# Modulated Mamba-2 mixer followed by a soft mixture-of-experts feed-forward layer

A Trainium2 kernel in raw Bass, and a series of changes to it. Each change is traced through the code, then its result is given.

The batches are split into two streams, j = 0 and 1, of `BP` = 2 batches each per pass, and every stream goes through `PASSES` = 2 passes of normalisation, projection, convolution, quadratic state-space mixing, output projection and soft routing to slots. Each engine runs its own program: SP moves data, PE does matmuls and transposes into eight PSUM banks (four per stream), ACT evacuates and applies table functions, DVE and Pool do the elementwise work and the roots. Within an engine, `pipeline` sorts the visits of both streams by a turn number. Between engines, `sem` gives one semaphore per stream, and `wait` computes its threshold as `it * n + k` from a declared count n per pass. After the passes come loops over expert pairs (`hidden`, `gelus`, `outputs`) and over batches (`combine` and the final stores).

## The inputs

The reference program's inputs, by name, type and shape:

~~~text
L0_attn_x: float32 [8, 256, 128]
L0_attn_norm_w: float32 [128]
L0_attn_in_proj_w: float32 [772, 128]
L0_attn_conv_w: float32 [256, 4]
L0_attn_conv_b: float32 [256]
L0_attn_A_log: float32 [4]
L0_attn_D: float32 [4]
L0_attn_dt_bias: float32 [4]
L0_attn_out_proj_w: float32 [128, 256]
L0_ffn_norm_gamma: float32 [128]
L0_ffn_slot_norm_gamma: float32 [128]
L0_ffn_slot_embeds: float32 [8, 64, 128]
L0_ffn_w1: float32 [8, 128, 512]
L0_ffn_b1: float32 [8, 512]
L0_ffn_w2: float32 [8, 512, 128]
L0_ffn_b2: float32 [8, 128]
L0_c: float32 [8, 128]
L0_wmod: float32 [128, 768]
~~~

## The kernel

This version passes the check below. Parts that the changes do not touch are left out, as marked.

~~~python
import concourse.bass as bass
from concourse import mybir
from contextlib import ExitStack
def kernel_body(
    nc: bass.Bass,
    x: bass.AP,
    norm_w: bass.AP,
    in_proj_w: bass.AP,
    conv_w: bass.AP,
    conv_b: bass.AP,
    A_log: bass.AP,
    D: bass.AP,
    dt_bias: bass.AP,
    out_proj_w: bass.AP,
    norm_gamma: bass.AP,
    slot_norm_gamma: bass.AP,
    slot_embeds: bass.AP,
    w1: bass.AP,
    b1: bass.AP,
    w2: bass.AP,
    b2: bass.AP,
    c: bass.AP,
    wmod: bass.AP,
    out: bass.AP,
):
    fp32, bf16, fp16 = mybir.dt.float32, mybir.dt.bfloat16, mybir.dt.float16
    ALU = mybir.AluOpType
    ACT = mybir.ActivationFunctionType
    AX = mybir.AxisListType
    B, L, DM = x.shape
    H = A_log.shape[0]
    DI = out_proj_w.shape[1]
    HD = DI // H
    TAPS = conv_w.shape[1]
    E, S, _ = slot_embeds.shape
    HID = w1.shape[2]
    P = 128
    CT = DI // P
    NT = L // P
    SL = E * S
    MT = SL // P
    HC = HID // P
    BP = 2
    TP = BP * NT
    W = BP * L
    LN_EPS, RMS_EPS, NORM_FLOOR = 1e-5, 1e-6, 1e-12
    ROWS = in_proj_w.shape[0]
    ROW_BLOCKS = ROWS // P
    Z0, X0, B0, C0 = 0, DI, 2 * DI, 2 * DI + P
    DT0 = 2 * DI + 2 * P
    ATANH = [1.0, 0.3333333366026371, 0.19999853165964765, 0.14296178997154504, 0.10853287900394966,
             0.1161216461223146]
    PART_ROW = 32
    ctx = ExitStack()
    with ctx:
        def sb(name, shape, dt=fp32):
            return ctx.enter_context(nc.sbuf_tensor(name, shape, dt))
        per_pass = {}
        def sem(name, count=1):
            per_pass[name] = count
            return name, [ctx.enter_context(nc.semaphore(f"{name}_{j}")) for j in range(2)]
        def wait(eng, s, j, it, k=None):
            name, sems = s
            n = per_pass[name]
            eng.wait_ge(sems[j], it * n + (n if k is None else k))
        def wait_before(eng, s, j, it):
            name, sems = s
            if it:
                eng.wait_ge(sems[j], it * per_pass[name])
# ... lines 70 to 100 left out
        RCB = RB2 + E
        RNW = RCB + CT
        RG, RSG = RNW + 1, RNW + 2
        VR = RSG + 1
# ... lines 105 to 116 left out
        def two(name, shape, dt=fp32):
            return [sb(f"{name}{j}", shape, dt) for j in range(2)]
# ... lines 119 to 131 left out
        BT = two("BT", [P, W])
        CTr = two("CTr", [P, W])
        dv = two("dv", [P, 8, TP * H])
        Q = two("Q", [P, TP, P], bf16)
# ... lines 136 to 149 left out
        bank = [ctx.enter_context(nc.psum_tensor(f"bank{i}", [P, 512], fp32)) for i in range(8)]
        s_c, s_vec, s_wmod, s_wmod_b, s_w, s_dt, s_wo, s_se, s_small = [
            ctx.enter_context(nc.semaphore(n))
            for n in ("s_c", "s_vec", "s_wmod", "s_wmod_b", "s_w", "s_dt", "s_wo", "s_se", "s_small")]
        s_pool = ctx.enter_context(nc.semaphore("s_pool"))
        s_pe0 = ctx.enter_context(nc.semaphore("s_pe0"))
        s_dve0 = ctx.enter_context(nc.semaphore("s_dve0"))
        s_act0 = ctx.enter_context(nc.semaphore("s_act0"))
        s_ready = ctx.enter_context(nc.semaphore("s_ready"))
        s_mod = ctx.enter_context(nc.semaphore("s_mod"))
        s_eo_ones = ctx.enter_context(nc.semaphore("s_eo_ones"))
        x_in = sem("x_in", 16)
        mods_in = sem("mods_in", 16 * BP)
        var_done = sem("var_done")
        root_done = sem("root_done", 2)
        h_done = sem("h_done")
        ms_done = sem("ms_done")
        basis_done = sem("basis_done", 2)
        xn_done = sem("xn_done")
        xnT_ps = sem("xnT_ps")
        xnT_done = sem("xnT_done")
        pool_own = sem("pool_own", 17)
        proj_ps = sem("proj_ps", 5)
        z_ps = sem("z_ps", 2)
        nabs_done = sem("nabs_done")
# ... lines 175 to 188 left out
        dtx_done = sem("dtx_done", 2)
        seg_ps = sem("seg_ps", 6)
        seg_done = sem("seg_done", 6)
        m_done = sem("m_done", 6)
        y_ps = sem("y_ps", 2)
        yg_done = sem("yg_done", 2)
        o_ps = sem("o_ps", 2)
        var2_done = sem("var2_done", 2)
        var_root_done = sem("var_root_done", 2)
        h2_done = sem("h2_done", 2)
        ms2_done = sem("ms2_done", 2)
        ms_root_done = sem("ms_root_done", 2)
        xn2_done = sem("xn2_done", 2)
        xn2T_ps = sem("xn2T_ps", 2)
        xn2T_done = sem("xn2T_done", 2)
        lt_ps = sem("lt_ps", 4)
        lt_done = sem("lt_done", 4)
        rshift_done = sem("rshift_done", 2)
        ls_ps = sem("ls_ps", 4)
# ... lines 208 to 214 left out
        slotsT_done = sem("slotsT_done", 2)
        STEPS = {"norm1": 2, "rest": 18}
        own_norm1 = sem("own_norm1", STEPS["norm1"])
        own_rest = sem("own_rest", STEPS["rest"])
        w1_sb = two("w1_sb", [P, HID])
        w2_sb = two("w2_sb", [P, HC, P])
        act_h = [zsT[0], zsT[1]], [xcT[0], xcT[1]]
        gate_bc = seg_e[0][:, 0:2, :].rearrange("p a (b d) -> p (a b) d", d=P)
        b2_bc = seg_e[0][:, 2, :].rearrange("p (m d) -> p m d", d=P)
        w1_in = sem("w1_in", 16)
        w2_in = sem("w2_in", 16)
        hid_ps = sem("hid_ps", HC)
        gelu_done = sem("gelu_done", HC)
        s_rows_bc = ctx.enter_context(nc.semaphore("s_rows_bc"))
        eo_sum = ctx.enter_context(nc.semaphore("eo_sum"))
        eo_ps = ctx.enter_context(nc.semaphore("eo_ps"))
        eo_done = ctx.enter_context(nc.semaphore("eo_done"))
        comb_out_ps = sem("comb_out_ps", NT)
        y_out = sem("y_out", NT)
        y_sent = sem("y_sent", 16 * NT)
        rden_done = ctx.enter_context(nc.semaphore("rden_done"))
        rden = two("rden", [P, NT])
        mod_dram = nc.dram_tensor("mod_dram", (B, 6 * P), fp32, kind="Internal").ap()
        PASSES = B // (2 * BP)
        EARLY = B - BP
        VV, NABS, EDT, U, U2, PP, DTH, WD = range(8)
        U4 = NABS
        POOL_VAR1, POOL_MS1, POOL_DT, POOL_BASIS, POOL_VAR, POOL_MS = 1, 2, 2, 13, 14, 16
        N_VEC, N_SMALL = 16 * 6, 16 * (3 + H)
        POOL_IDENT, POOL_IDENT_B, POOL_ALL = 2, 12, 16
        POOL_SE = POOL_ALL + 2
        PE_C, PE_MOD, PE_W, PE_VEC, PE_ROWS, PE_WO, PE_SE = 1, (2, 5), 3, 4, 6, 7, 8
        DVE_C, DVE_CS, DVE_VEC, DVE_G, DVE_ROWS, DVE_GATED = 1, 3, 4, 5, 6, 10
        ACT_TANH = 1
        ACT_WIN = ACT_TANH + 2
        ACT_SE = ACT_WIN + MT
        ACT_SE_UNIT = ACT_SE + 1
        ACT_SMALL = ACT_SE_UNIT + 1
        ACT_WO = ACT_SMALL + 1
        ACT_SN = ACT_WO + 1
        ACT_RSM = ACT_SN + 1
        def pipeline(eng, visits, once=()):
            todo = sorted([(turns[j + 2 * it], n, j, it) for n, (turns, _) in enumerate(visits)
                           for it in range(PASSES) for j in range(2)]
                          + [(turn, n, None, None) for n, (turn, _) in enumerate(once)])
            for _, n, j, it in todo:
                if j is None:
                    once[n][1]()
                    continue
                visits[n][1](j, it)
        def of_batch(bi):
            return slice(bi * NT, (bi + 1) * NT)
        def tile_cols(t, n=P):
            return slice(t * n, t * n + n)
        block = ctx.enter_context(nc.Block())
        @block.sync
        def _(sp):
            x_v = x.rearrange("b (n p) d -> p (b n) d", p=P)
            out_v = out.rearrange("b (n p) d -> p (b n) d", p=P)
            def load_x(j, it):
                sp.dma_start(xin[j][:, :, :], x_v[:, bass.ds(it * 2 * TP + j * TP, TP), :]).then_inc(x_in[1][j], 16)
            sp.dma_start(c_nat[:, :], c).then_inc(s_c, 16)
            load_x(0, 0)
# ... lines 278 to 303 left out
            def next_x(j, it):
                if it == 0:
                    return
                wait_before(sp, basis_done, j, it)
                load_x(j, it)
            def next_mods(j, it):
                if it == 0:
                    return
                wait_before(sp, h2_done, j, it)
                load_mods(j, it)
            def send_parts(j, it):
                wait(sp, ksm_done, j, it)
                if j == 1 and it == 0:
                    sp.wait_ge(s_act0, ACT_RSM)
                wait_before(sp, y_ps, j, it)
                sp.dma_start(rsm[j][0:3, :, :], ksm[j][PART_ROW:PART_ROW + 3 * H, :]).then_inc(rsm_in[1][j], 16)
            pipeline(sp, [((4, 3, 2, 5), next_x), ((6, 7, 8, 9), next_mods), ((0, 1, 10, 11), send_parts)])
            def load_w1(j, it):
                sp.dma_start(w1_sb[j][:, :], w1[bass.ds(it * 2 + j, 1), :, :].rearrange("o d h -> d (o h)")
                             ).then_inc(w1_in[1][j], 16)
            def load_w2(j, it):
                sp.dma_start(w2_sb[j][:, :, :],
                             w2[bass.ds(it * 2 + j, 1), :, :].rearrange("o (c p) d -> p (o c) d", p=P)
                             ).then_inc(w2_in[1][j], 16)
            for j in range(2):
                load_w1(j, 0)
            for j in range(2):
                load_w2(j, 0)
            wait(sp, slotsT_done, 0, PASSES - 1)
            sp.dma_start(gate_bc, mod_dram[:, 5 * P:6 * P].rearrange("(o b) d -> o b d", o=1).broadcast_to((P, B, P))
                         ).then_inc(s_rows_bc, 16)
            for e in range(2):
                sp.dma_start(b2_bc[e * S:(e + 1) * S, :, :],
                             b2.rearrange("(o m e) d -> o e m d", o=1, e=2)[:, e, :, :].broadcast_to((S, MT, P))
                             ).then_inc(s_rows_bc, 16)
            for it in range(E // 2 - 1):
                for j in range(2):
                    wait(sp, hid_ps, j, it)
                    load_w1(j, it + 1)
                sp.wait_ge(eo_ps, 2 * (it + 1))
                for j in range(2):
                    load_w2(j, it + 1)
            for it in range(B // 2):
                for j in range(2):
                    for n in range(NT):
                        wait(sp, y_out, j, it, n + 1)
                        t = (it * 2 + j) * NT + n
                        sp.dma_start(out_v[:, bass.ds(t, 1), :], x1tok[:, bass.ds(t, 1), :]).then_inc(y_sent[1][j], 16)
            for j in range(2):
                wait(sp, y_sent, j, B // 2 - 1)
        @block.gpsimd
        def _(pool):
# ... lines 356 to 377 left out
            def slot_roots():
                pool.wait_ge(s_act0, ACT_SE)
                nc.gpsimd.tensor_scalar(se_r[:, :], se_ss[:, :], NORM_FLOOR ** 2 / DM, None, ALU.max).then_inc(s_pool, 1)
                pool.wait_ge(s_pool, POOL_ALL + 1)
                nc.gpsimd.tensor_tensor(se_r[:, :], se_r[:, :], neg_half[:, 0:MT], ALU.pow).then_inc(s_pool, 1)
            def inverse_root(kind, done, at, ready, src, k, tiles):
                def visit(j, it):
                    wait(pool, done, j, it, k)
                    nc.gpsimd.tensor_scalar(root[j][:, tiles], src(j)[:, tiles],
                                            (LN_EPS, RMS_EPS, NORM_FLOOR ** 2 / DM)[kind], None,
                                            ALU.max if kind == 2 else ALU.add).then_inc(pool_own[1][j], 1)
                    wait(pool, pool_own, j, it, at)
                    nc.gpsimd.tensor_tensor(root[j][:, tiles], root[j][:, tiles], neg_half[:, tiles], ALU.pow
                                            ).then_inc(ready[1][j], 1)
                return visit
            def var_root(bi):
                return inverse_root(0, var2_done, POOL_VAR + bi, var_root_done, variances, bi + 1, of_batch(bi))
            def ms_root(bi):
                return inverse_root(2, ms2_done, POOL_MS + bi, ms_root_done, mean_squares, bi + 1, of_batch(bi))
            def add_basis(j, it):
                wait(pool, h_done, j, it)
                wait(pool, mods_in, j, it)
                for bi in range(BP):
# ... lines 401 to 405 left out
                nc.gpsimd.tensor_tensor(basis[j][:, :, :], basis[j][:, :, :], xin[j][:, :, :], ALU.add
                                        ).then_inc(basis_done[1][j], 1)
            variances = lambda j: mv[j][:, :, 1]
            mean_squares = lambda j: ms[j][:, :]
            def gate_weights(j, it):
                if it == 0:
                    pool.wait_ge(s_act0, ACT_WO)
                wait_before(pool, o_ps, j, it)
                for bi in range(BP):
                    q = nc.gpsimd.tensor_tensor(wo_gated[j][:, bi, :, :], woT[:, :, :],
                                                mods_bc[j][:, bi, 2, :].unsqueeze(1).broadcast_to((P, CT, P)), ALU.mult)
                q.then_inc(basis_done[1][j], 1)
            def softplus(j, it):
                d = dv[j]
# ... lines 420 to 460 left out
        def _(pe):
            def mm(o, lhsT, rhs, start=True, stop=True):
                return nc.tensor.matmul(o, lhsT, rhs, start=start, stop=stop)
# ... lines 464 to 470 left out
            def first_mods(j):
                o = bank[5 + j][:, :].rearrange("p (b m d) -> p b m d", b=BP, m=2)
                for bi in range(BP):
                    b = j * BP + bi
                    nc.tensor.matmul(o[:, bi, :, :].rearrange("p m d -> p (m d)"), cs[:, b:b + 1].broadcast_to((P, P)),
                                     wmod_sb[:, 0:2 * P], start=bi == 0, stop=False, skip_group_check=True)
                nc.tensor.matmul(o[:, :, 1, :], one.broadcast_to((P, P)), one.unsqueeze(1).broadcast_to((P, BP, P)),
                                 start=False, stop=True, skip_group_check=True).then_inc(s_pe0, 1)
# ... lines 479 to 514 left out
                def visit(j, it):
                    wait(pe, xn2_done, j, it, bi + 1)
                    for n in range(NT):
                        q = nc.tensor.transpose(bank[4 * j + bi][:, L + n * P:L + (n + 1) * P],
                                                xn2tok[j][:, bi * NT + n, 0:P], ident[:, :])
                    q.then_inc(xn2T_ps[1][j], 1)
# ... lines 521 to 534 left out
            def project2(j, it):
                wait(pe, nabs_done, j, it)
                mm(bank[4 * j + 3][:, :], winT[:, C0:C0 + P], xnT[j][:, :]).then_inc(proj_ps[1][j], 1)
                wait(pe, xbc_done, j, it, 3)
                mm(bank[4 * j + 2][:, :], winT[:, Z0:Z0 + P], xnT[j][:, :]).then_inc(z_ps[1][j], 1)
            def project3(j, it):
                wait(pe, xbc_done, j, it, 4)
                mm(bank[4 * j + 3][:, :], winT[:, Z0 + P:Z0 + 2 * P], xnT[j][:, :]).then_inc(z_ps[1][j], 1)
            def scores(j, it):
                wait(pe, xbc_done, j, it)
                for bi in range(BP):
# ... lines 546 to 548 left out
                    mm(o[:, 0:L], BT[j][:, t0:t0 + P], CTr[j][:, t0:t0 + L])
                    mm(o[:, L:L + P], BT[j][:, t0 + P:t0 + L], CTr[j][:, t0 + P:t0 + L]).then_inc(g_ps[1][j], 1)
            def running_sums(j, it):
                wait(pe, w_done, j, it)
# ... lines 553 to 556 left out
                o4 = o[:, 0:TP * H].rearrange("p (b n h) -> p b n h", b=BP, n=NT)
                mm(o4[:, :, 1, :], ones_sq[:, :], w4[:, :, 0, :], start=False).then_inc(cum_ps[1][j], 1)
            def part_rows(j, it):
                wait(pe, parts_done, j, it)
# ... lines 561 to 574 left out
            def segment(f):
                def visit(j, it):
# ... lines 577 to 583 left out
                    if f >= 2:
                        wait(pe, seg_done, j, it, f - 1)
                    if g < 2:
                        mm(o[:, :], ksm[j][:, bi * L:bi * L + P],
# ... lines 588 to 596 left out
            def y_of(bi):
                def visit(j, it):
                    wait(pe, dtx_done, j, it, bi + 1)
                    if it == 0:
                        pe.wait_ge(s_act0, ACT_SMALL)
                    for k in range(CT):
                        nc.tensor.matmul(bank[4 * j + bi][:, k * L:(k + 1) * L], diag_d[:, k, :],
# ... lines 604 to 617 left out
            def project_out(bi):
                def visit(j, it):
                    wait(pe, yg_done, j, it, bi + 1)
                    wait(pe, basis_done, j, it)
                    for n in range(NT):
                        t = bi * NT + n
                        for k in range(CT):
                            q = mm(bank[4 * j + bi][:, tile_cols(n)], xhT[j][:, k, tile_cols(t)], wo_gated[j][:, bi, k, :],
                                   start=k == 0, stop=k == CT - 1)
                    q.then_inc(o_ps[1][j], 1)
                return visit
            def by_token(j, bi, n):
                return bank[4 * j + (2, 0)[bi] + n]
            def by_slot(j, bi, n):
                return bank[4 * j + (0, 2)[bi] + n]
            def logits(bi):
                def visit(j, it):
                    wait(pe, xn2T_done, j, it, bi + 1)
                    if bi:
                        wait(pe, comb_done, j, it, 2)
                    else:
                        wait(pe, seg_done, j, it)
                    for n in range(NT):
                        mm(by_token(j, bi, n)[:, :], xn2T[j][:, tile_cols(bi * NT + n)],
                           snT[:, :]).then_inc(lt_ps[1][j], 1)
                return visit
            def t_logits(bi):
                def visit(j, it):
                    if bi:
                        wait(pe, slotsT_done, j, it, bi)
                    else:
                        wait(pe, xn2T_done, j, it, 2)
                    wait(pe, lt_done, j, it, 2 * bi + 2)
                    for m in range(MT):
                        o = by_slot(j, bi, m // 2)
                        for n in range(NT):
                            at = (m % 2) * L + n * P
                            q = nc.tensor.matmul(o[:, at:at + P], lt_sb[j][:, n, tile_cols(m)], ident[:, :],
                                                 is_transpose=True, start=at == 0, stop=at == 512 - P,
                                                 skip_group_check=True)
                        if m % 2:
                            q.then_inc(ls_ps[1][j], 1)
                return visit
# ... lines 661 to 678 left out
            def fill_slots(bi):
                def visit(j, it):
                    wait(pe, disp_done, j, it, 2 * bi + 2)
                    for m in range(MT):
                        o = by_token(j, bi, m // 2)[:, (m % 2) * (P + 1):(m % 2 + 1) * (P + 1)]
                        for n in range(NT):
                            q = mm(o, e_disp[j][:, n, tile_cols(m)], xn2tok[j][:, bi * NT + n, :],
                                   start=n == 0, stop=n == NT - 1)
                        if m % 2:
                            q.then_inc(slots_ps[1][j], 1)
                return visit
            def t_slots(bi):
                def visit(j, it):
                    wait(pe, slots_done, j, it, bi + 1)
                    wait(pe, comb_done, j, it, 2 * bi + 2)
                    for m in range(MT):
                        q = nc.tensor.transpose(bank[4 * j + 2][:, tile_cols(m)], slots[j][:, m, :], ident[:, :])
                    q.then_inc(slotsT_ps[1][j], 1)
                return visit
# ... lines 698 to 701 left out
                      ((24, 32, 84, 92), y_of(0)), ((27, 33, 87, 93), segment(4)), ((29, 34, 88, 94), segment(5)),
                      ((30, 36, 90, 96), project_out(0)), ((35, 38, 95, 98), y_of(1)),
                      ((37, 39, 97, 99), project_out(1)), ((40, 44, 100, 103), t_xn2(0)),
                      ((41, 45, 101, 105), logits(0)), ((42, 47, 102, 106), t_xn2(1)),
                      ((43, 48, 104, 108), t_logits(0)), ((46, 50, 107, 110), shifts(0)),
                      ((49, 52, 109, 113), fill_slots(0)), ((51, 54, 111, 115), logits(1)),
                      ((53, 56, 112, 116), t_slots(0)), ((55, 58, 114, 118), t_logits(1)),
                      ((57, 60, 117, 120), shifts(1)), ((59, 63, 119, 121), fill_slots(1)),
                      ((62, 67, 122, 123), t_slots(1))]
            def early_hidden():
                wait(pe, slotsT_done, 0, PASSES - 1)
                wait(pe, slotsT_done, 1, 0)
                wait(pe, w1_in, 0, 0)
                for k in range(HC):
                    nc.tensor.matmul(bank[k][:, 0:EARLY * S], w1_sb[0][:, tile_cols(k)],
                                     slotsT[:, 0, 0:EARLY, :].rearrange("p b s -> p (b s)"),
                                     start=True, stop=False, skip_group_check=True)
            pipeline(pe, visits, once=[(0, lambda: first_mods(1)), (1, mod_products), (3, t_wo), (5, t_slot_embeds),
                                       (124, early_hidden)])
            for j in range(2):
                wait(pe, slotsT_done, j, PASSES - 1)
            def hidden(it):
                for j in range(2):
                    wait(pe, w1_in, j, it)
                    b0 = EARLY if it == 0 and j == 0 else 0
                    for k in range(HC):
                        if j == 0:
                            wait_before(pe, gelu_done, 1, it)
                        else:
                            wait(pe, gelu_done, 0, it, k + 1)
                        nc.tensor.matmul(bank[k][:, b0 * S:], w1_sb[j][:, tile_cols(k)],
                                         slotsT[:, it * 2 + j, b0:, :].rearrange("p b s -> p (b s)"),
                                         start=b0 == 0, stop=True, skip_group_check=True).then_inc(hid_ps[1][j], 1)
            def outputs(it):
                if it >= 2:
                    pe.wait_ge(eo_done, 2 * (it - 1))
                for g in range(2):
                    o = bank[4 + 2 * (it % 2) + g]
                    for k in range(HC):
                        if g == 0:
                            for j in range(2):
                                wait(pe, w2_in, j, it)
                                wait(pe, gelu_done, j, it, k + 1)
                        for b in range(4):
                            for j in range(2):
                                at = (4 * g + b) * S
                                q = nc.tensor.matmul(o[j * S:(j + 1) * S, tile_cols(b)],
                                                     act_h[j][k // 2][:, k % 2, at:at + S], w2_sb[j][:, k, :],
                                                     start=k == 0 and b == 0, stop=k == HC - 1,
                                                     skip_group_check=True)
                    q.then_inc(eo_ps, 1)
            for it in range(E // 2):
                hidden(it)
                outputs(it)
            def combine(b):
                j, it = b % 2, b // 2
                for n in range(NT):
# ... lines 759 to 763 left out
            for b in range(B):
                if b % 4 == 0:
                    pe.wait_ge(eo_done, E - 1 + b // 4)
                wait_before(pe, y_out, b % 2, b // 2)
                combine(b)
        @block.scalar
        def _(act):
            A = nc.scalar.activation
            act.dma_start(wmod_sb[:, 0:2 * P], wmod[:, 0:2 * P]).then_inc(s_wmod, 16)
            nc.scalar.preload_act_table(ACT.Exp)
            act.wait_ge(s_dve0, DVE_C)
            A(cs_t[:, :], cT[:, :], ACT.Tanh, scale=0.5).then_inc(s_act0, 1)
            act.dma_start(dt_nat[:, :], in_proj_w[DT0:ROWS, :]).then_inc(s_dt, 16)
            vecs = [
# ... lines 778 to 784 left out
            for r0, n, src in vecs:
                act.dma_start(vec_nat[r0:r0 + n, :], src).then_inc(s_vec, 16)
            def rsm_rows(j):
                act.wait_ge(s_pool, POOL_ALL)
                return A(rsm[j][:, :, :], blk[:, 1, :].unsqueeze(2).broadcast_to((P, H, W)), ACT.Copy)
            rsm_rows(0)
            def slot_squares():
                act.wait_ge(s_se, 16)
                for m in range(MT):
                    A(se_sq[:, :], se_nat[:, m, :], ACT.Square, scale=float(DM) ** -0.5,
                      accum_out=se_ss[:, m:m + 1]).then_inc(s_act0, 1)
                    act.wait_ge(s_act0, ACT_SE - MT + m + 1)
            def scale_win():
                act.wait_ge(s_dve0, DVE_VEC)
                act.wait_ge(s_pe0, PE_W)
                w = vecT[:, RNW:RNW + 1]
                A(winT[:, 0:512], bank[1][:, :], ACT.Identity, scale=w).then_inc(s_act0, 1)
                A(winT[:, 512:ROWS], bank[2][:, 0:ROWS - 512], ACT.Identity, scale=w).then_inc(s_act0, 1)
            def unit_slots():
                act.wait_ge(s_pool, POOL_SE)
                for m in range(MT):
                    q = A(se_nat[:, m, :], se_nat[:, m, :], ACT.Identity, scale=se_r[:, m:m + 1])
                q.then_inc(s_act0, 1)
            def copy_wo():
                act.wait_ge(s_pe0, PE_WO)
                A(woT[:, :, :], bank[7][:, 0:CT * P].rearrange("p (k d) -> p k d", k=CT), ACT.Copy).then_inc(s_act0, 1)
            def copy_sn():
                act.wait_ge(s_dve0, DVE_G)
                act.wait_ge(s_pe0, PE_SE)
                A(snT[:, :], bank[4][:, :], ACT.Identity, scale=g_all[:, :]).then_inc(s_act0, 1)
            def small_rows():
                act.wait_ge(s_small, N_SMALL)
                A(expA_t[:, :], expA_row[:, :], ACT.Exp)
                for k in range(CT):
                    q = A(diag_d[:, k, :], ident[:, :], ACT.Identity, scale=d_col[:, k:k + 1])
                q.then_inc(s_act0, 1)
            def mods(j, it, bi):
                return bass.ds(it * 2 * BP + j * BP + bi, 1)
# ... lines 823 to 827 left out
            def mean_squares1(j, it):
                wait(act, h_done, j, it)
                squares(j, xntok[j], range(TP)).then_inc(ms_done[1][j], 1)
            def mean_squares2(bi):
                def visit(j, it):
                    wait(act, h2_done, j, it, bi + 1)
                    squares(j, xn2tok[j], range(bi * NT, (bi + 1) * NT)).then_inc(ms2_done[1][j], 1)
                return visit
            def copy_xnT(j, it):
                wait(act, xnT_ps, j, it)
                A(xnT[j][:, :], bank[4 * j + 3][:, :], ACT.Copy).then_inc(xnT_done[1][j], 1)
            def copy_xn2T(bi):
                def visit(j, it):
                    wait(act, xn2T_ps, j, it, bi + 1)
                    A(xn2T[j][:, bi * L:(bi + 1) * L], bank[4 * j + bi][:, L:2 * L], ACT.Copy
                      ).then_inc(xn2T_done[1][j], 1)
                return visit
            def first_tap(j, it):
# ... lines 846 to 849 left out
                wait(act, proj_ps, j, it, 4)
                A(BT[j][:, :], bank[4 * j + 2][:, :], ACT.Copy).then_inc(xbc_done[1][j], 1)
            def exp_dt(j, it):
                wait(act, nabs_done, j, it)
                A(dv[j][:, EDT, :], dv[j][:, NABS, :], ACT.Exp).then_inc(edt_done[1][j], 1)
            def copy_c(j, it):
                wait(act, proj_ps, j, it, 5)
                A(CTr[j][:, :], bank[4 * j + 3][:, :], ACT.Copy).then_inc(xbc_done[1][j], 1)
            def silu_z(k):
                def visit(j, it):
                    wait(act, z_ps, j, it, k + 1)
                    A(zsT[j][:, k, :], bank[4 * j + 2 + k][:, :], ACT.Silu).then_inc(silu_done[1][j], 1)
                return visit
            def silu_x(k):
                def visit(j, it):
                    wait(act, conv_done, j, it, k + 1)
                    A(xhT[j][:, k, :], xcT[j][:, k, :], ACT.Silu).then_inc(silu_done[1][j], 1)
                return visit
# ... lines 868 to 872 left out
            def copy_parts(j, it):
                wait(act, parts_ps, j, it)
                A(ksm[j][:, :], bank[4 * j + 2][:, :].bitcast(bf16)[:, 0:W], ACT.Copy).then_inc(ksm_done[1][j], 1)
            def decay(f):
                def visit(j, it):
                    wait(act, seg_ps, j, it, f + 1)
                    if f >= 3:
                        wait(act, m_done, j, it, f - 2)
                    A(seg_e[j][:, f % 3, :], bank[4 * j + 2 + f % 2][:, :], ACT.Exp).then_inc(seg_done[1][j], 1)
                return visit
            def copy_logits(bi):
                def visit(j, it):
                    for n in range(NT):
                        wait(act, lt_ps, j, it, 2 * bi + n + 1)
                        A(lt_sb[j][:, n, :], bank[4 * j + (2, 0)[bi] + n][:, :], ACT.Copy).then_inc(lt_done[1][j], 1)
                return visit
            def exps(bi):
                def visit(j, it):
                    for n in range(NT):
                        wait(act, shift_ps, j, it, 4 * bi + n + 1)
                        A(e_disp[j][:, n, :], bank[4 * j + (2, 0)[bi] + n][:, :], ACT.Exp).then_inc(disp_done[1][j], 1)
                    for m2 in range(2):
                        wait(act, shift_ps, j, it, 4 * bi + NT + m2 + 1)
                        A(combT[:, mods(j, it, bi), 2 * m2:2 * m2 + 2, :].rearrange("p b m t -> p (b m t)"),
                          bank[4 * j + (0, 2)[bi] + m2][:, :], ACT.Exp).then_inc(comb_done[1][j], 1)
                return visit
            def copy_slotsT(bi):
                def visit(j, it):
                    wait(act, slotsT_ps, j, it, bi + 1)
                    A(slotsT[:, :, mods(j, it, bi), :].rearrange("p e b s -> p e (b s)"),
                      bank[4 * j + 2][:, :].rearrange("p (e s) -> p e s", e=E),
                      ACT.Identity, scale=vecT[:, RG:RG + 1]).then_inc(slotsT_done[1][j], 1)
                return visit
            visits = [((0, 6, 53, 56), mean_squares1), ((3, 12, 61, 65), copy_xnT), ((7, 14, 63, 68), exp_dt),
                      ((8, 15, 64, 69), first_tap), ((9, 17, 66, 73), copy_c), ((16, 22, 70, 76), silu_z(0)),
                      ((18, 24, 71, 78), silu_z(1)), ((19, 25, 72, 79), silu_x(0)), ((20, 26, 74, 80), silu_x(1)),
                      ((21, 29, 75, 83), copy_scores), ((23, 31, 77, 85), copy_parts), ((27, 33, 81, 87), decay(0)),
                      ((28, 34, 82, 88), decay(1)), ((30, 35, 84, 89), decay(2)), ((32, 38, 86, 92), decay(3)),
                      ((36, 39, 90, 93), decay(4)), ((37, 40, 91, 94), decay(5)),
                      ((41, 42, 95, 98), mean_squares2(0)), ((43, 47, 96, 101), mean_squares2(1)),
                      ((44, 48, 97, 102), copy_xn2T(0)), ((45, 49, 99, 103), copy_logits(0)),
                      ((46, 50, 100, 104), copy_xn2T(1)), ((51, 52, 105, 106), exps(0)),
                      ((54, 57, 107, 109), copy_logits(1)), ((55, 58, 108, 110), copy_slotsT(0)),
                      ((59, 60, 111, 112), exps(1)), ((62, 67, 113, 114), copy_slotsT(1))]
            pipeline(act, visits, once=[(1, scale_win), (2, slot_squares), (4, unit_slots), (5, small_rows),
                                        (10, copy_wo), (11, copy_sn), (13, lambda: rsm_rows(1).then_inc(s_act0, 1))])
            def gelus(it):
                for j in range(2):
                    for k in range(HC):
                        wait(act, hid_ps, j, it, k + 1)
                        if it:
                            act.wait_ge(eo_ps, 2 * it)
                        A(act_h[j][k // 2][:, k % 2, :], bank[k][:, :], ACT.Gelu,
                          bias=vecT[:, bass.ds(it * 2 * HC + (RB1 + j * HC + k), 1)]).then_inc(gelu_done[1][j], 1)
            for it in range(E // 2):
                gelus(it)
        @block.vector
        def _(dve):
            V = nc.vector
            n0 = [0]
            def step0(q):
                n0[0] += 1
                q.then_inc(s_dve0, 1)
                dve.wait_ge(s_dve0, n0[0])
            dve.wait_ge(s_pe0, PE_C)
            step0(V.tensor_copy(cT[:, :], bank[0][:, P:P + B]))
            assert n0[0] == DVE_C
            dve.wait_ge(s_act0, ACT_TANH)
            step0(V.scalar_tensor_tensor(cs[:, :], cs_t[:, :], 1.0, cT[:, :], ALU.add, ALU.mult))
            step0(V.tensor_scalar(cs[:, :], cs[:, :], 0.5, None, ALU.mult))
            assert n0[0] == DVE_CS
            done = [{own_norm1[0]: 0, own_rest[0]: 0} for _ in range(2)]
            def step(j, it, q, own=own_rest):
                name, sems = own
                done[j][name] = done[j][name] % per_pass[name] + 1
                q.then_inc(sems[j], 1)
                wait(dve, own, j, it, done[j][name])
            def x1_tile(j, it, t, n=1):
                return x1tok[:, bass.ds(it * 2 * TP + (j * TP + t), n), :]
# ... lines 952 to 966 left out
                def visit(j, it):
                    statistics_of(j, it, 1, range(bi * NT, (bi + 1) * NT), own_rest, var2_done)
                    wait(dve, var2_done, j, it, bi + 1)
                    wait(dve, mods_in, j, it)
                    centre(j, it, 1, [bi], own_rest)
# ... lines 972 to 1018 left out
            def modulate1(j, it):
                wait(dve, root_done, j, it, 1)
                modulation(j, it, 0, range(BP)).then_inc(h_done[1][j], 1)
            def modulate2(bi):
                def visit(j, it):
                    wait(dve, var_root_done, j, it, bi + 1)
                    modulation(j, it, 1, [bi]).then_inc(h2_done[1][j], 1)
                return visit
            def unit1(j, it):
# ... lines 1028 to 1031 left out
                def visit(j, it):
                    wait(dve, ms_root_done, j, it, bi + 1)
                    V.tensor_tensor(xn2tok[j][:, of_batch(bi), 0:P], hh[j][:, of_batch(bi), :],
                                    root[j][:, of_batch(bi)].unsqueeze(2).broadcast_to((P, NT, P)), ALU.mult
                                    ).then_inc(xn2_done[1][j], 1)
# ... lines 1037 to 1076 left out
                            chains[n] = None
                            continue
                        if q is not None:
                            done[j][name] = done[j][name] % per_pass[name] + 1
                            last[n] = done[j][name]
                            q.then_inc(sems[j], 1)
            def parts(j, it):
                wait(dve, cum_ps, j, it)
                cum = bank[4 * j + 2][:, 0:TP * H].rearrange("p (t h) -> p t h", h=H)
                r = dv[j][:, PP, :].rearrange("p (t h) -> p t h", h=H)
                def part(i):
                    return Q[j][:, :, PART_ROW + i * H:PART_ROW + (i + 1) * H]
                step(j, it, V.tensor_copy(part(0), cum))
                step(j, it, V.tensor_tensor(r, cum, part(0), ALU.subtract))
                step(j, it, V.tensor_copy(part(1), r))
                step(j, it, V.tensor_tensor(r, r, part(1), ALU.subtract))
                V.tensor_copy(part(2), r).then_inc(parts_done[1][j], 1)
            def dt_times_x(j, it):
                for bi in range(BP):
# ... lines 1096 to 1101 left out
            def weigh(f):
                def visit(j, it):
                    bi, g = divmod(f, 3)
                    wait(dve, seg_done, j, it, f + 1)
                    if f >= 3:
                        wait(dve, y_ps, j, it, 1)
                    if g < 2:
                        n, s = 2, gm[j][:, bi, 0:2, :].rearrange("p n t -> p (n t)")
                    else:
                        n, s = H, gm[j][:, bi, 2, :]
                    w = 512 // n
                    V.tensor_tensor(seg_m[j][:, g, :].rearrange("p (h t) -> p h t", h=n),
                                    seg_e[j][:, g, :].rearrange("p (h t) -> p h t", h=n),
                                    s.unsqueeze(1).broadcast_to((P, n, w)), ALU.mult).then_inc(m_done[1][j], 1)
                return visit
            def gate(bi):
                def visit(j, it):
                    wait(dve, y_ps, j, it, bi + 1)
                    v = (slice(None), slice(None), slice(bi * L, (bi + 1) * L))
                    V.tensor_tensor(xhT[j][v], bank[4 * j + bi][:, :].rearrange("p (k t) -> p k t", k=CT), zsT[j][v],
                                    ALU.mult).then_inc(yg_done[1][j], 1)
                return visit
            def x1(bi):
                def visit(j, it):
                    wait(dve, basis_done, j, it, 1)
                    wait(dve, o_ps, j, it, bi + 1)
                    step(j, it, V.tensor_tensor(x1_tile(j, it, bi * NT, NT),
                                                bank[4 * j + bi][:, 0:L].rearrange("p (t d) -> p t d", t=NT),
                                                basis[j][:, of_batch(bi), :], ALU.add))
                return visit
            def token_max(bi):
                def visit(j, it):
                    wait(dve, lt_done, j, it, 2 * bi + 2)
                    with nc.allow_low_precision("the shift of a softmax"):
                        V.reduce_max(rshift[j][:, :], lt_sb[j][:, :, :], AX.X).then_inc(rshift_done[1][j], 1)
                return visit
            def slot_max(bi):
                def visit(j, it):
                    for m2 in range(2):
                        wait(dve, ls_ps, j, it, 2 * bi + m2 + 1)
                        with nc.allow_low_precision("the shift of a softmax"):
                            q = V.reduce_max(cshift[j][:, 2 * m2:2 * m2 + 2],
                                             bank[4 * j + (0, 2)[bi] + m2][:, :].rearrange("p (m t) -> p m t", m=2), AX.X)
                    q.then_inc(cshift_done[1][j], 1)
                return visit
            def norm_slots(bi):
                def visit(j, it):
                    ps = [bank[4 * j + (2, 0)[bi] + m2][:, 0:2 * (P + 1)].rearrange("p (m d) -> p m d", m=2) for m2 in range(2)]
                    for m2 in range(2):
                        wait(dve, slots_ps, j, it, 2 * bi + m2 + 1)
                        q = V.reciprocal(rcs[j][:, 2 * m2:2 * m2 + 2], ps[m2][:, :, P])
                    step(j, it, q)
                    for m2 in range(2):
                        q = V.tensor_tensor(slots[j][:, 2 * m2:2 * m2 + 2, :], ps[m2][:, :, 0:P],
                                            rcs[j][:, 2 * m2:2 * m2 + 2].unsqueeze(2).broadcast_to((P, 2, P)), ALU.mult)
                    q.then_inc(slots_done[1][j], 1)
# ... lines 1158 to 1180 left out
            for it in range(B // 2):
                for j in range(2):
                    for n in range(NT):
# ... lines 1184 to 1188 left out
                        V.scalar_tensor_tensor(x1tok[:, t, :], ps[:, 0:P], rden[j][:, n:n + 1],
                                               x1tok[:, t, :], ALU.mult, ALU.add).then_inc(y_out[1][j], 1)
_INS = ["L0_attn_x", "L0_attn_norm_w", "L0_attn_in_proj_w", "L0_attn_conv_w", "L0_attn_conv_b", "L0_attn_A_log",
        "L0_attn_D", "L0_attn_dt_bias", "L0_attn_out_proj_w", "L0_ffn_norm_gamma", "L0_ffn_slot_norm_gamma",
        "L0_ffn_slot_embeds", "L0_ffn_w1", "L0_ffn_b1", "L0_ffn_w2", "L0_ffn_b2", "L0_c", "L0_wmod"]
def kernel(**inputs):
# ... lines 1195 to 1200 left out
    for name in _INS:
        a = _np.ascontiguousarray(inputs[name])
        arrays[f"in_{name}_dram"] = a
        args.append(nc.dram_tensor(f"in_{name}_dram", a.shape, _mybir.dt.from_np(a.dtype), kind="ExternalInput").ap())
    shape = inputs["L0_attn_x"].shape
    args.append(nc.dram_tensor("out_0_dram", shape, _mybir.dt.float32, kind="ExternalOutput").ap())
# ... lines 1207 to 1210 left out
~~~

## The check

Each version is built for the chip and then run in the instruction-level simulator with its race detector on. The run must end, and the outputs must be finite and agree with the reference within bounds. A version can fail by a data race (a PSUM bank conflict among them), a semaphore race, a deadlock, NaN or inf, wrong values, a read of memory that it has not written, or a refusal by the build. The simulator fills memory that was never written with NaN and refuses most reads of bytes that still belong to an earlier tile.

## Change 1, to the kernel above

This one passes the check and is taken as given; a later change starts from it.

~~~diff
--- before.py
+++ after.py
@@ -221,6 +221,12 @@
         act_h = [zsT[0], zsT[1]], [xcT[0], xcT[1]]
         gate_bc = seg_e[0][:, 0:2, :].rearrange("p a (b d) -> p (a b) d", d=P)
         b2_bc = seg_e[0][:, 2, :].rearrange("p (m d) -> p m d", d=P)
+        AHEAD, AHEAD_B = 2, B // 2
+        w1_ahead = [t[:, :, :].rearrange("p t d -> p (t d)") for t in xntok]
+        pre = [t[:, :, :].rearrange("p t d -> p (t d)") for t in xin], [t[:, :] for t in xnT]
+        w1_ahead_in = sem("w1_ahead_in", 16)
+        pre_ps = sem("pre_ps", HC // 2)
+        pre_done = sem("pre_done", HC // 2)
         w1_in = sem("w1_in", 16)
         w2_in = sem("w2_in", 16)
         hid_ps = sem("hid_ps", HC)
~~~

## Change 2, on top of change 1

~~~diff
--- before.py
+++ after.py
@@ -332,6 +332,10 @@
                              w2[bass.ds(it * 2 + j, 1), :, :].rearrange("o (c p) d -> p (o c) d", p=P)
                              ).then_inc(w2_in[1][j], 16)
             for j in range(2):
+                wait(sp, xnT_ps, j, PASSES - 1)
+                sp.dma_start(w1_ahead[j], w1[AHEAD + j:AHEAD + j + 1, :, :].rearrange("o d h -> d (o h)")
+                             ).then_inc(w1_ahead_in[1][j], 16)
+            for j in range(2):
                 load_w1(j, 0)
             for j in range(2):
                 load_w2(j, 0)
@@ -643,6 +647,8 @@
                         wait(pe, comb_done, j, it, 2)
                     else:
                         wait(pe, seg_done, j, it)
+                        if it == PASSES - 1:
+                            wait(pe, pre_done, j, 0)
                     for n in range(NT):
                         mm(by_token(j, bi, n)[:, :], xn2T[j][:, tile_cols(bi * NT + n)],
                            snT[:, :]).then_inc(lt_ps[1][j], 1)
@@ -714,6 +720,18 @@
                       ((53, 56, 112, 116), t_slots(0)), ((55, 58, 114, 118), t_logits(1)),
                       ((57, 60, 117, 120), shifts(1)), ((59, 63, 119, 121), fill_slots(1)),
                       ((62, 67, 122, 123), t_slots(1))]
+            def ahead_hidden(j):
+                def visit():
+                    wait(pe, seg_done, j, PASSES - 1)
+                    for i in range(2):
+                        wait(pe, slotsT_done, i, 0)
+                    wait(pe, w1_ahead_in, j, 0)
+                    for k in range(HC):
+                        q = mm(bank[4 * j + 2 + k // 2][:, tile_cols(k % 2, AHEAD_B * S)], w1_ahead[j][:, tile_cols(k)],
+                               slotsT[:, AHEAD + j, 0:AHEAD_B, :].rearrange("p b s -> p (b s)"))
+                        if k % 2:
+                            q.then_inc(pre_ps[1][j], 1)
+                return visit
             def early_hidden():
                 wait(pe, slotsT_done, 0, PASSES - 1)
                 wait(pe, slotsT_done, 1, 0)
@@ -723,13 +741,14 @@
                                      slotsT[:, 0, 0:EARLY, :].rearrange("p b s -> p (b s)"),
                                      start=True, stop=False, skip_group_check=True)
             pipeline(pe, visits, once=[(0, lambda: first_mods(1)), (1, mod_products), (3, t_wo), (5, t_slot_embeds),
-                                       (124, early_hidden)])
+                                       (100.5, ahead_hidden(0)), (104.5, ahead_hidden(1)), (124, early_hidden)])
             for j in range(2):
                 wait(pe, slotsT_done, j, PASSES - 1)
             def hidden(it):
                 for j in range(2):
                     wait(pe, w1_in, j, it)
-                    b0 = EARLY if it == 0 and j == 0 else 0
+                    e = it * 2 + j
+                    b0 = EARLY if e == 0 else AHEAD_B if e in (AHEAD, AHEAD + 1) else 0
                     for k in range(HC):
                         if j == 0:
                             wait_before(pe, gelu_done, 1, it)
@@ -737,7 +756,7 @@
                             wait(pe, gelu_done, 0, it, k + 1)
                         nc.tensor.matmul(bank[k][:, b0 * S:], w1_sb[j][:, tile_cols(k)],
                                          slotsT[:, it * 2 + j, b0:, :].rearrange("p b s -> p (b s)"),
-                                         start=b0 == 0, stop=True, skip_group_check=True).then_inc(hid_ps[1][j], 1)
+                                         start=e > 0, stop=True, skip_group_check=True).then_inc(hid_ps[1][j], 1)
             def outputs(it):
                 if it >= 2:
                     pe.wait_ge(eo_done, 2 * (it - 1))
@@ -909,6 +928,14 @@
                       bank[4 * j + 2][:, :].rearrange("p (e s) -> p e s", e=E),
                       ACT.Identity, scale=vecT[:, RG:RG + 1]).then_inc(slotsT_done[1][j], 1)
                 return visit
+            def copy_ahead(j):
+                def visit():
+                    for n in range(HC // 2):
+                        wait(act, pre_ps, j, 0, n + 1)
+                        if j == 0:
+                            wait(act, basis_done, n, PASSES - 1)
+                        A(pre[j][n], bank[4 * j + 2 + n][:, :], ACT.Copy).then_inc(pre_done[1][j], 1)
+                return visit
             visits = [((0, 6, 53, 56), mean_squares1), ((3, 12, 61, 65), copy_xnT), ((7, 14, 63, 68), exp_dt),
                       ((8, 15, 64, 69), first_tap), ((9, 17, 66, 73), copy_c), ((16, 22, 70, 76), silu_z(0)),
                       ((18, 24, 71, 78), silu_z(1)), ((19, 25, 72, 79), silu_x(0)), ((20, 26, 74, 80), silu_x(1)),
@@ -921,15 +948,21 @@
                       ((54, 57, 107, 109), copy_logits(1)), ((55, 58, 108, 110), copy_slotsT(0)),
                       ((59, 60, 111, 112), exps(1)), ((62, 67, 113, 114), copy_slotsT(1))]
             pipeline(act, visits, once=[(1, scale_win), (2, slot_squares), (4, unit_slots), (5, small_rows),
-                                        (10, copy_wo), (11, copy_sn), (13, lambda: rsm_rows(1).then_inc(s_act0, 1))])
+                                        (10, copy_wo), (11, copy_sn), (13, lambda: rsm_rows(1).then_inc(s_act0, 1)),
+                                        (97.5, copy_ahead(0)), (101.5, copy_ahead(1))])
             def gelus(it):
                 for j in range(2):
+                    e = it * 2 + j
+                    b1_of = [vecT[:, RB1 + e * HC + k:RB1 + e * HC + k + 1] for k in range(HC)]
                     for k in range(HC):
-                        wait(act, hid_ps, j, it, k + 1)
+                        o, at = act_h[j][k // 2][:, k % 2, :], 0
                         if it:
                             act.wait_ge(eo_ps, 2 * it)
-                        A(act_h[j][k // 2][:, k % 2, :], bank[k][:, :], ACT.Gelu,
-                          bias=vecT[:, bass.ds(it * 2 * HC + (RB1 + j * HC + k), 1)]).then_inc(gelu_done[1][j], 1)
+                        if e in (AHEAD, AHEAD + 1):
+                            at = AHEAD_B * S
+                            A(o[:, 0:at], pre[j][k // 2][:, tile_cols(k % 2, at)], ACT.Gelu, bias=b1_of[k])
+                        wait(act, hid_ps, j, it, k + 1)
+                        A(o[:, at:], bank[k][:, at:], ACT.Gelu, bias=b1_of[k]).then_inc(gelu_done[1][j], 1)
             for it in range(E // 2):
                 gelus(it)
         @block.vector
@@ -1089,7 +1122,7 @@
             def parts(j, it):
                 wait(dve, cum_ps, j, it)
                 cum = bank[4 * j + 2][:, 0:TP * H].rearrange("p (t h) -> p t h", h=H)
-                r = dv[j][:, PP, :].rearrange("p (t h) -> p t h", h=H)
+                r = bank[4 * j + 2][:, TP * H:2 * TP * H].rearrange("p (t h) -> p t h", h=H)
                 def part(i):
                     return Q[j][:, :, PART_ROW + i * H:PART_ROW + (i + 1) * H]
                 step(j, it, V.tensor_copy(part(0), cum))
~~~

The change computes part of experts `AHEAD` and `AHEAD + 1`'s hidden layer during the last pass, parks it in `pre`, and moves `r` in `parts` to PSUM. Two things are to be checked: whether `w1_ahead`, `pre` and banks `4 * j + 2` and `4 * j + 3` are free when written, and whether PE and ACT reach `ahead_hidden` and `copy_ahead` without waiting on each other in a cycle.

SP loads `w1_ahead[j]`, a view of `xntok[j]`, after `wait(sp, xnT_ps, j, PASSES - 1)`, the count of the last pass's transposes. `copy_ahead(0)` writes `xin[n]` after 4 counts of `basis_done[n]`, past the Pool add that reads it. `copy_ahead(1)` writes `xnT` after ACT's `silu_z(1)` at turns 71 and 78, which waited for `project3`. `seg_done` at 12 means that ACT has read banks `4 * j + 2` and `4 * j + 3`; `logits(0)`, their next writer, waits for `pre_done`. `r` shares the bank of `cum`, one PSUM input per instruction, before `parts_done`. All are free.

ACT's `copy_xn2T(0)` at 97 and 102 already waits for PE turns 100 and 103. `ahead_hidden(0)` at 100.5 adds waits on ACT turns 91, 67 and 62 and on SP's load, behind ACT turn 85. `ahead_hidden(1)` at 104.5 follows `t_logits(0)`, which needs ACT turns 99 and 100, before `copy_ahead(1)` at 101.5. The `basis_done` wait in `copy_ahead(0)` asks for the counts that `project_out(0)` already waited for at PE turns 90 and 96. No awaited visit stands behind its waiter, so no cycle forms.

Verdict: it passes the check.

Result: the version passed the check.

## Change 3, on top of change 2

~~~diff
--- before.py
+++ after.py
@@ -741,7 +741,7 @@
                                      slotsT[:, 0, 0:EARLY, :].rearrange("p b s -> p (b s)"),
                                      start=True, stop=False, skip_group_check=True)
             pipeline(pe, visits, once=[(0, lambda: first_mods(1)), (1, mod_products), (3, t_wo), (5, t_slot_embeds),
-                                       (100.5, ahead_hidden(0)), (104.5, ahead_hidden(1)), (124, early_hidden)])
+                                       (124, early_hidden)])
             for j in range(2):
                 wait(pe, slotsT_done, j, PASSES - 1)
             def hidden(it):
~~~

The change removes both `ahead_hidden` entries from the PE pipeline's `once` list and leaves `copy_ahead`, the `pre_done` wait in `logits` and the `pre` reads in `gelus` in place. Two things are to be checked: whether every `pre_ps` count that `copy_ahead` waits for is still produced by some instruction, and whether the `pre_done` wait in `logits` can still be met on the last pass.

`copy_ahead` is the waiter on `pre_ps`, and the line that raises it is `q.then_inc(pre_ps[1][j], 1)` inside `ahead_hidden`. That function is still defined but no longer listed, so both `pre_ps` semaphores stay at 0. ACT still carries `(97.5, copy_ahead(0))`, whose first step is `wait(act, pre_ps, j, 0, n + 1)` with n = 0, a wait for 1. ACT stops there, and its visits from turn 98 on are not reached.

`pre_done` is raised only by the two copies in `copy_ahead`, behind that wait, so it stays at 0. On PE, `logits(0)` for j = 0 on pass 1 stands at turn 101 and waits for `pre_done[0]` at `HC // 2` = 2. PE stops as well and produces no further logits or slots.

The other engines starve behind these two. `slotsT_done[0]` keeps the 2 counts of pass 0, and SP's `wait(sp, slotsT_done, 0, PASSES - 1)` needs 4. No engine holds the missing increment, and the run deadlocks.

Verdict: it deadlocks.

Result: the version deadlocked.

~~~text
DeadlockException: Deadlock detected!
simulate(): machine quiescent with 37 timeline(s) still parked — deadlock:
  core 0 I-103: parked on SemWait { wait: SyncWait { sync_type: semaphore, id: 224, ant_name: Some("slotsT_done_0"), wait_mode: sem_ge_imm, wait_value: Some(4), wait_reg: None }, receive_overhead_ns: 0 }
  core 0 I-1076: parked on DeviceAcquire { device: Engine { engine: PE, component: WAIT_STAGE }, role: OTHER, parts: DeviceParts { mask: 65535, mode: 0 } }
  core 0 I-1076: parked on SemWait { wait: SyncWait { sync_type: semaphore, id: 234, ant_name: Some("pre_done_0"), wait_mode: sem_ge_imm, wait_value: Some(2), wait_reg: None }, receive_overhead_ns: 29 }
  core 0 I-1077: parked on DeviceAcquire { device: Engine { engine: PE, component: WAIT_STAGE }, role: OTHER, parts: DeviceParts { mask: 65535, mode: 0 } }
[cut]
~~~

## Change 4, to the kernel above

~~~diff
--- before.py
+++ after.py
@@ -230,8 +230,8 @@
         eo_ps = ctx.enter_context(nc.semaphore("eo_ps"))
         eo_done = ctx.enter_context(nc.semaphore("eo_done"))
         comb_out_ps = sem("comb_out_ps", NT)
-        y_out = sem("y_out", NT)
-        y_sent = sem("y_sent", 16 * NT)
+        y_out = sem("y_out")
+        y_sent = sem("y_sent", 16)
         rden_done = ctx.enter_context(nc.semaphore("rden_done"))
         rden = two("rden", [P, NT])
         mod_dram = nc.dram_tensor("mod_dram", (B, 6 * P), fp32, kind="Internal").ap()
~~~

The change lowers the declared per-round counts of `y_out` from `NT` to 1 and of `y_sent` from `16 * NT` to 16, leaving their increments and waits as they are. Two things are to be checked: whether each `y_out` wait before a store from `x1tok` still covers that tile's final vector write, and whether the closing `y_sent` wait still covers every output DMA.

`wait` asks for `it * n + k`, with n the declared count, while the DVE still adds one count to `y_out[j]` for each of the NT = 2 tiles of a batch. SP's wait for a tile is now `it + n + 1`. At `it` = 1, n = 0, j = 0 that is 2, which batch 0 alone supplies, so the store of batch 2's first tile is not behind its vector write. The closing `y_sent` wait is for 3 * 16 + 16 = 64, while eight DMAs add 128. Neither place holds.

A third user of the count breaks earlier. `wait_before(pe, y_out, b % 2, b // 2)` asks for 1 at b = 2, so PE may start `combine(2)` on stream 0's PSUM after batch 0's first tile, while the DVE's second `scalar_tensor_tensor` still reads `ps`. The Trainium skill's page "PSUM — Partial Sum Buffer" calls two engines in one bank and quadrant a collision. SP reaches `it` = 1 only after `y_out[1]` is 2, so the PSUM conflict is met first.

Verdict: it fails with a data race.

Result: the version failed with a data race.

~~~text
PsumBankConflict: PSUM bank conflict (core 0): PE WRITE(bank1) and the earlier DVE READ(bank1) both use PSUM bank 1, partitions 0-31, and nothing orders them: the earlier instruction is DVE instruction #336 and engine PE is only synchronized with DVE instructions through #334. Two engines may not access one 2048-byte PSUM bank within the same 32-partition quadrant at the same time, reads included and whether or not their bytes overlap (here partitions 0-127 on DVE and 0-127 on PE): the bank is one single-ported RAM per partition and the hardware does not arbitrate. On trn2 the NEFF runs to completion and NRT reports TRAINIUM_NC_ERROR_TYPE_PSUM_COLLISION (NRT_EXEC_COMPLETED_WITH_ERR, code 1004), a colliding read can return corrupted data and a colliding Activation or DVE write is mostly dropped; measured for every pairing of a PE write, an Activation read or write and a DVE read or write in one block, clean across quadrants and across banks. Order the two with a semaphore wait, or put them on different banks. (neuron-cc's scheduler fences such pairs, in a pass concourse does not run; Tile serializes the accesses to each PSUM bank.)
[cut]
~~~

## Change 5, to the kernel above

~~~diff
--- before.py
+++ after.py
@@ -162,7 +162,7 @@
         mods_in = sem("mods_in", 16 * BP)
         var_done = sem("var_done")
         root_done = sem("root_done", 2)
-        h_done = sem("h_done")
+        h_done = sem("h_done", TP)
         ms_done = sem("ms_done")
         basis_done = sem("basis_done", 2)
         xn_done = sem("xn_done")
@@ -195,7 +195,7 @@
         o_ps = sem("o_ps", 2)
         var2_done = sem("var2_done", 2)
         var_root_done = sem("var_root_done", 2)
-        h2_done = sem("h2_done", 2)
+        h2_done = sem("h2_done", TP)
         ms2_done = sem("ms2_done", 2)
         ms_root_done = sem("ms_root_done", 2)
         xn2_done = sem("xn2_done", 2)
~~~

The change raises the declared per-pass counts of `h_done` and `h2_done` to `TP`, leaving the printed increments in `modulate1` and `modulate2` alone. Two things are to be checked: whether `h_done` receives `TP` increments per pass, so that `mean_squares1` and `add_basis` can proceed, and whether `h2_done` receives enough for the later-pass thresholds in `mean_squares2` and `next_mods`.

`modulate1` ends in one `.then_inc(h_done[1][j], 1)`, so `h_done[j]` gains 1 per pass and 2 over both passes. `mean_squares1` and `add_basis` give no k, so on pass 0 they now wait for `TP` = 4. `mean_squares1` for j = 0 has turn 0, the first visit of ACT's pipeline, and ACT stops there with the count at 1. No `ms_done` follows, so the Pool has no mean squares to take roots of. SP's `send_parts` at turn 0 waits for `ksm_done`, which ACT's `copy_parts` would raise at turn 23; `next_x` for pass 1 stands behind it at turn 2. Even a second `modulate1` would bring the count only to 2, so the wait for 4 cannot be met.

`modulate2` gives `h2_done[j]` 2 counts per pass. On pass 1 `mean_squares2` would wait for 5 and 6 against a total of 4, and `next_mods` for 4 where pass 0 supplies 2. That is a second fault, but its ACT visits begin at turn 95, behind turn 0. The run deadlocks at `h_done[0]`.

Verdict: it deadlocks.

Result: the version deadlocked.

~~~text
DeadlockException: Deadlock detected!
simulate(): machine quiescent with 41 timeline(s) still parked — deadlock:
  core 0 I-1738: parked on DeviceAcquire { device: Engine { engine: Activation, component: WAIT_STAGE }, role: OTHER, parts: DeviceParts { mask: 65535, mode: 0 } }
  core 0 I-1738: parked on SemWait { wait: SyncWait { sync_type: semaphore, id: 124, ant_name: Some("h_done_0"), wait_mode: sem_ge_imm, wait_value: Some(4), wait_reg: None }, receive_overhead_ns: 8 }
  core 0 I-1739: parked on DeviceAcquire { device: Engine { engine: Activation, component: WAIT_STAGE }, role: OTHER, parts: DeviceParts { mask: 65535, mode: 0 } }
  core 0 I-1740: parked on DeviceAcquire { device: Engine { engine: Activation, component: WAIT_STAGE }, role: OTHER, parts: DeviceParts { mask: 65535, mode: 0 } }
[cut]
~~~

## Change 6, on top of change 2

~~~diff
--- before.py
+++ after.py
@@ -762,16 +762,27 @@
                     pe.wait_ge(eo_done, 2 * (it - 1))
                 for g in range(2):
                     o = bank[4 + 2 * (it % 2) + g]
+                    ahead = it == AHEAD // 2 and g == 0
                     for k in range(HC):
                         if g == 0:
                             for j in range(2):
                                 wait(pe, w2_in, j, it)
+                                if ahead:
+                                    wait(pe, pre_done, j, 0, HC // 2 + k + 1)
+                                else:
+                                    wait(pe, gelu_done, j, it, k + 1)
+                        elif ahead:
+                            for j in range(2):
                                 wait(pe, gelu_done, j, it, k + 1)
                         for b in range(4):
                             for j in range(2):
                                 at = (4 * g + b) * S
+                                if ahead:
+                                    h = pre[j][k // 2][:, k % 2 * AHEAD_B * S + at:k % 2 * AHEAD_B * S + at + S]
+                                else:
+                                    h = act_h[j][k // 2][:, k % 2, at:at + S]
                                 q = nc.tensor.matmul(o[j * S:(j + 1) * S, tile_cols(b)],
-                                                     act_h[j][k // 2][:, k % 2, at:at + S], w2_sb[j][:, k, :],
+                                                     h, w2_sb[j][:, k, :],
                                                      start=k == 0 and b == 0, stop=k == HC - 1,
                                                      skip_group_check=True)
                     q.then_inc(eo_ps, 1)
@@ -950,21 +961,28 @@
             pipeline(act, visits, once=[(1, scale_win), (2, slot_squares), (4, unit_slots), (5, small_rows),
                                         (10, copy_wo), (11, copy_sn), (13, lambda: rsm_rows(1).then_inc(s_act0, 1)),
                                         (97.5, copy_ahead(0)), (101.5, copy_ahead(1))])
+            def b1_of(e, k):
+                return vecT[:, RB1 + e * HC + k:RB1 + e * HC + k + 1]
+            def gelus_ahead():
+                for j in range(2):
+                    for k in range(HC):
+                        h = pre[j][k // 2][:, tile_cols(k % 2, AHEAD_B * S)]
+                        wait(act, pre_done, j, 0, k // 2 + 1)
+                        A(h, h, ACT.Gelu, bias=b1_of(AHEAD + j, k)).then_inc(pre_done[1][j], 1)
             def gelus(it):
                 for j in range(2):
                     e = it * 2 + j
-                    b1_of = [vecT[:, RB1 + e * HC + k:RB1 + e * HC + k + 1] for k in range(HC)]
+                    at = AHEAD_B * S if e in (AHEAD, AHEAD + 1) else 0
                     for k in range(HC):
-                        o, at = act_h[j][k // 2][:, k % 2, :], 0
+                        wait(act, hid_ps, j, it, k + 1)
                         if it:
                             act.wait_ge(eo_ps, 2 * it)
-                        if e in (AHEAD, AHEAD + 1):
-                            at = AHEAD_B * S
-                            A(o[:, 0:at], pre[j][k // 2][:, tile_cols(k % 2, at)], ACT.Gelu, bias=b1_of[k])
-                        wait(act, hid_ps, j, it, k + 1)
-                        A(o[:, at:], bank[k][:, at:], ACT.Gelu, bias=b1_of[k]).then_inc(gelu_done[1][j], 1)
+                        A(act_h[j][k // 2][:, k % 2, at:], bank[k][:, at:], ACT.Gelu, bias=b1_of(e, k)
+                          ).then_inc(gelu_done[1][j], 1)
             for it in range(E // 2):
                 gelus(it)
+                if it == 0:
+                    gelus_ahead()
         @block.vector
         def _(dve):
             V = nc.vector
@@ -1122,7 +1140,7 @@
             def parts(j, it):
                 wait(dve, cum_ps, j, it)
                 cum = bank[4 * j + 2][:, 0:TP * H].rearrange("p (t h) -> p t h", h=H)
-                r = bank[4 * j + 2][:, TP * H:2 * TP * H].rearrange("p (t h) -> p t h", h=H)
+                r = dv[j][:, PP, :].rearrange("p (t h) -> p t h", h=H)
                 def part(i):
                     return Q[j][:, :, PART_ROW + i * H:PART_ROW + (i + 1) * H]
                 step(j, it, V.tensor_copy(part(0), cum))
~~~

The change applies Gelu in place on `pre` after the first expert pair, lets `outputs` read that half from `pre`, and returns `r` in `parts` to `dv`. Two things are to be checked: whether the `pre_done` thresholds in `logits`, `gelus_ahead` and `outputs` each name the intended write of `pre`, and whether `outputs` reads from `act_h` only columns that `gelus` wrote for that pair.

`copy_ahead(j)` brings `pre_done[j]` to 2, the value `logits` waits for. `gelus_ahead` waits for `k // 2 + 1`, the copy into `pre[j][k // 2]`, and adds four counts. `outputs` at `it` = 1, g = 0 waits for 3 to 6, one per Gelu. Each threshold names its write.

For experts 2 and 3 `gelus` writes `act_h` from column `AHEAD_B * S` = 256, and g = 1 reads from `4 * S` = 256. The columns agree, so what remains is their order. `ahead` contains `g == 0`; at g = 1 it is false, and `elif ahead:` is never taken. At `it` = 1, g = 0 waits only for `w2_in` and `pre_done`, and g = 1 waits for nothing.

`hidden(1)` waited for every `gelu_done[0]` count of that pair in its j = 1 loop, which covers `act_h[0]`. No line waits for `gelu_done[1]` of the pair before `outputs(1)` ends. The first exposed read is k = 0, j = 1 into `bank[7]`: `act_h[1][0]`, which is `xcT[0]`, from column 256, unordered against ACT's Gelu that writes it. That is a data race.

Verdict: it fails with a data race.

Result: the version failed with a data race.

~~~text
RaceCondition: Single-core race (core 0)
READ(xcT0) without proper synchronization with prior op WRITE(xcT0) which is Activation instruction #223, but this READ is only synchronized with Activation instructions through #222.
Prior Instruction I-2180 : ACT Activation wait:S[eo_ps]>=2 out=[dt.float32@xcT0_set+256:[[1024, 128], [1, 256]]] in=[dt.float32@bank0_set+256:[[512, 128], [1, 256]], dt.float32@vecT_set+12:[[45, 128], [1, 1]], 1, 0] func=ActivationFunctionType.Gelu  update:S[gelu_done_1]++1
Current Instruction I-1442 :  PE Matmult out=[dt.float32@bank7_set+32768:[[512, 64], [1, 128]]] in=[dt.float32@w2_sb1_set:[[512, 128], [1, 128]], dt.float32@xcT0_set+256:[[1024, 128], [1, 64]]] start_tensor_calc=True stop_tensor_calc=False tile_size=(128, 64) tile_position=(0, 64) 
~~~
